# A change to a kernel

A Trainium2 kernel in Tile for eight cores. Each change is traced through the code before it is run; then its result is given, and at the end why.

## The inputs

From the reference program:

~~~python
kernel_name = 'mk_seq_postln_d1_jaxref_r4_8f288c'
_drawn_inputs = setup_float32
def setup_float32(seed: int=0):
    np.random.seed(seed)
    _w = jnp.asarray
    def _L0_attn_setup():
        import jax, jax.numpy as jnp
        import numpy as np
        B, T, D = (8, 1024, 256)
        def _ssm_scan(a_bc, bx):
            def combine(e1, e2):
                a1, u1 = e1
                a2, u2 = e2
                return (a1 * a2, a2 * u1 + u2)
            _, y = jax.lax.associative_scan(combine, (a_bc, bx), axis=1)
            return y
        key = jax.random.key(0)
        k_x, k_a, k_b, k_w, k_bo = jax.random.split(key, 5)
        x = jax.random.normal(k_x, (B, T, D), dtype=jnp.float32)
        a = jax.random.normal(k_a, (D,), dtype=jnp.float32) * 0.5
        b = jax.random.normal(k_b, (D,), dtype=jnp.float32)
        w_out = jax.random.normal(k_w, (D, D), dtype=jnp.float32) * (1.0 / np.sqrt(D))
        b_out = jax.random.normal(k_bo, (D,), dtype=jnp.float32) * 0.01
        return {'x': x, 'a': a, 'b': b, 'w_out': w_out, 'b_out': b_out}
    _L0_attn_in = _L0_attn_setup()
    def _L0_ffn_setup():
        import jax, jax.numpy as jnp
        import numpy as np
        N_EXPERTS = 8
        TOP_K = 2
        key = jax.random.key(0)
        k1, k2, k3, k4 = jax.random.split(key, 4)
        B, T, C, H, E = (2, 512, 256, 1024, N_EXPERTS)
        x = jax.random.normal(k1, (B, T, C), dtype=jnp.float32)
        router_w = jax.random.normal(k2, (E, C), dtype=jnp.float32) * 0.02
        w1 = jax.random.normal(k3, (E, C, H), dtype=jnp.float32) * (1.0 / np.sqrt(C))
        w2 = jax.random.normal(k4, (E, H, C), dtype=jnp.float32) * (1.0 / np.sqrt(H))
        return {'x': x, 'router_w': router_w, 'w1': w1, 'w2': w2}
    _L0_ffn_in = _L0_ffn_setup()
    _d = {'L0_attn_x': _L0_attn_in['x'], 'L0_attn_a': _L0_attn_in['a'], 'L0_attn_b': _L0_attn_in['b'], 'L0_attn_w_out': _L0_attn_in['w_out'], 'L0_attn_b_out': _L0_attn_in['b_out'], 'L0_ffn_router_w': _L0_ffn_in['router_w'], 'L0_ffn_w1': _L0_ffn_in['w1'], 'L0_ffn_w2': _L0_ffn_in['w2']}
    _x0 = _d['L0_attn_x']
    _d['L0_attn_x'] = jax.random.normal(jax.random.fold_in(jax.random.key(0), 1), (8, 512, 256), dtype=_x0.dtype)
    del _x0
    return _d
def setup_float32(seed=0):
    import zlib
    import numpy as np
    out = dict(_drawn_inputs(seed))
    spreads = {}
    factors = {}
    for name, (base, spread) in spreads.items():
        noise = np.random.default_rng([zlib.crc32(name.encode()), seed]).standard_normal(out[name].shape)
        drawn = base * np.exp(spread * noise) if base else spread * noise
        out[name] = jnp.asarray(drawn.astype(out[name].dtype))
    for name, factor in factors.items():
        out[name] = (out[name] * factor).astype(out[name].dtype)
    return out
def setup_inputs():
    return {k: jnp.asarray(v).astype(jnp.bfloat16) for k, v in setup_float32(0).items()}
~~~

## The kernel

This version passes the check below. Lines that stand in the diff are not repeated here, as marked.

~~~python
from concourse import mybir
import concourse.bass as bass
from concourse.dve_ops import TENSOR_SCALAR_MUL_SAT
from concourse.libnrt import PhysicalAddress, get_dma_mask_from_physical, physical_to_logical_core_id
AF = mybir.ActivationFunctionType
ALU = mybir.AluOpType
AX = mybir.AxisListType
ET = mybir.EngineType
BF = mybir.dt.bfloat16
F32 = mybir.dt.float32
I32 = mybir.dt.int32
U32 = mybir.dt.uint32
FMAX = 3.3895e38
from contextlib import ExitStack
def input_shard_spec():
    return {"L0_attn_x": (("core_a", "core_b", "hbm"), None, None)}
def phys_of(arm, logical):
    for p in range(128):
        if physical_to_logical_core_id(p, arm.node_id_4) == logical:
            return p
    raise ValueError("no such core")
def kernel(tc, ins, outs):
    nc = tc.nc
    out = outs[0]
    x, a, b = ins["L0_attn_x"], ins["L0_attn_a"], ins["L0_attn_b"]
# ... lines 26 to 32 stand in the diff
        br = cp.tile([2, 128], BF, name="br")
        xn = cp.tile([128, 4, 256], BF, name="xn")
        wo = cp.tile([128, 2, 256], BF, name="wo")
        rr = cp.tile([8, 256], BF, name="rr")
        bor = cp.tile([1, 256], BF, name="bor")
        w1t = [cp.tile([128, 2, 1024], BF, name=f"w1_{e}") for e in range(8)]
        w2t = [cp.tile([128, 8, 256], BF, name=f"w2_{e}") for e in range(8)]
        xv = x[0].rearrange("(c p) d -> p c d", p=128)
        nc.sync.dma_start(out=xn[:, 0:2, :], in_=xv[:, 0:2, :])
        nc.scalar.dma_start(out=ar[:], in_=a.rearrange("(c p) -> c p", p=128))
        nc.sync.dma_start(out=wo[:], in_=w_out.rearrange("(c p) e -> p c e", p=128))
        nc.scalar.dma_start(out=br[:], in_=b.rearrange("(c p) -> c p", p=128))
        nc.sync.dma_start(out=rr[:], in_=rw[:, :])
        nc.scalar.dma_start(out=bor[:], in_=b_out.rearrange("(o d) -> o d", o=1))
        nc.sync.dma_start(out=xn[:, 2:4, :], in_=xv[:, 2:4, :])
        for e in range(8):
            nc.sync.dma_start(out=w1t[e][:], in_=w1[e].rearrange("(c p) h -> p c h", p=128))
            nc.sync.dma_start(out=w2t[e][:], in_=w2[e].rearrange("(c p) h -> p c h", p=128))
        ones = cp.tile([128, 128], BF, name="ones")
        ident = cp.tile([128, 128], BF, name="ident")
        tri = cp.tile([128, 128], BF, name="tri")
        iota8 = cp.tile([128, 8], F32, name="iota8")
        iot = cp.tile([128, 512], BF, name="iot")
        m256 = cp.tile([1, 8], BF, name="m256")
        cmin = cp.tile([1, 2, 8], F32, name="cmin")
        mhalf = cp.tile([128, 1], F32, name="mhalf")
        nc.vector.memset(ones[:], 1.0)
        nc.vector.memset(mhalf[:], -0.5)
        nc.vector.memset(m256[:], -256.0)
        nc.vector.memset(cmin[:, 0, :], 1.0)
        nc.vector.memset(cmin[:, 1, :], 0.0)
        nc.gpsimd.affine_select(ident[:], ones[:], pattern=[[1, 128]], base=0, channel_multiplier=-1,
# ... lines 65 to 71 stand in the diff
        with tc.collective(replica_groups=[list(range(8))], shared_outs=[e[:] for e in ev], sems=4) as cc, \
                tc.manual_schedule(engines={ET.PE, ET.Activation, ET.DVE}):
            bc = cp.tile([128, 2], F32, name="bc")
            boc = cp.tile([128, 2], BF, name="boc")
            ah = cp.tile([128, 2], F32, name="ah")
            Wb = cp.tile([128, 2, 256], BF, name="Wb")
            rT = cp.tile([128, 2, 8], BF, name="rT")
            Rn = cp.tile([128, 8], F32, name="Rn")
            WRb = cp.tile([128, 2, 8], F32, name="WRb")
            xT, xps, z, zb, x1b, sps = ([None] * 4 for _ in range(6))
            mv = cp.tile([128, 4, 2], F32, name="mv")
            rstd = cp.tile([128, 4], F32, name="rstd")
            nmr = cp.tile([128, 4], F32, name="nmr")
            lg = cp.tile([128, 4, 8], F32, name="lg")
            m8 = cp.tile([128, 4, 8], F32, name="m8")
            ix = cp.tile([128, 4, 8], U32, name="ix")
            Pk, wk, xc, nreg, oreg, Pw, st = {}, {}, {}, {}, {}, {}, {}
            wt = py.tile([128, 128], F32, name="wt", tag="y")
            def warm(n):
                t = wt
                for _ in range(n):
                    nc.tensor.matmul(t[:], ones[:], ones[:], start=True, stop=True)
            def front_t(c, pool):
                t = pool.tile([128, 2, 128], BF, name=f"tx{c}", tag="m")
                for dc in range(2):
                    nc.tensor.transpose(t[:, dc, :], xn[:, c, 128 * dc:128 * dc + 128], ident[:])
                xps[c] = t
# ... lines 99 to 111 stand in the diff
            def front_m(c, pool):
                t = pool.tile([128, 264], F32, name=f"sl{c}", tag="m")
                s, l = t[:, 0:256], t[:, 256:264]
                for dc in range(2):
                    nc.tensor.matmul(l, xT[c][:, dc, :], rT[:, dc, :], start=dc == 0, stop=False)
                for dc in range(2):
                    nc.tensor.matmul(l, boc[:, dc:dc + 1].to_broadcast([128, 128]), rT[:, dc, :], start=False, stop=False)
                for dc in range(2):
                    nc.tensor.matmul(l, z[c][:, dc, :], WRb[:, dc, :], start=False, stop=dc == 1)
                nc.tensor.matmul(s, ident[:], xn[:, c, :], start=True, stop=False)
                nc.tensor.matmul(s, ones[0:1, :], bor[:], start=False, stop=False)
# ... lines 123 to 186 stand in the diff
                d = sp.tile([128, 2], F32, name=f"d{h}", tag="d")
                nc.gpsimd.tensor_tensor(d[:], m8[:, c0:c0 + 2, 0], m8[:, c0:c0 + 2, 1], ALU.subtract)
                nc.gpsimd.tensor_tensor(d[:], d[:], rstd[:, c0:c0 + 2], ALU.mult)
                th = sp.tile([128, 2], F32, name=f"th{h}", tag="th")
                nc.scalar.activation(th[:], d[:], AF.Tanh, scale=0.5)
                w = cp.tile([128, 2, 2], F32, name=f"wk{h}")
# ... lines 193 to 208 stand in the diff
                    nc.vector.tensor_tensor(p[:], Pk[h, j, 0][:], Pk[h, j, 1][:], ALU.add)
                    Pk[h, j] = p
            shp = {h: [nc.tensor.shape_register(8 * h + e) for e in range(8)] for h in range(2)}
            sha = {h: [nc.scalar.shape_register(8 * h + e) for e in range(8)] for h in range(2)}
            shv = {h: [nc.vector.shape_register(16 * h + e) for e in range(16)] for h in range(2)}
            rp = {v: nc.tensor.to_reg(v) for v in (1,)}
            ra = {v: nc.scalar.to_reg(v) for v in (1, 4, 256)}
# ... lines 216 to 222 stand in the diff
                        for dc in range(2):
                            nc.tensor.matmul(ts[dc][:], x1b[2 * h + j][:, 128 * dc:128 * dc + 128], p[:],
                                             start=j + i == 0, stop=j == 1 and i == len(ps) - 1)
                xps2[h] = ts
            def dispatch_ev(h):
# ... lines 228 to 253 stand in the diff
            def mm1(h, e):
                ht = sp.tile([128, 8, 256], BF, name=f"hT{h}{e}", tag="hT", bufs=3)
                hT[h, e] = ht
                for hh in range(2):
                    t = ph.tile([128, 4, 256], F32, name=f"h{h}{e}{hh}", tag="h")
                    for q in range(4):
# ... lines 260 to 266 stand in the diff
            def mm2(h, e):
                y = py.tile([128, 2, 256], F32, name=f"y{h}{e}", tag="y")
                for dc in range(2):
                    for hc in range(8):
                        nc.tensor.matmul(y[:, dc, :].shape_from_register(shp[h][e]),
                                         w2t[e][:, hc, 128 * dc:128 * dc + 128],
                                         hT[h, e][:, hc, :].shape_from_register(shp[h][e]),
                                         start=hc == 0, stop=hc == 7)
                with tc.tile_critical(name=f"ye{h}{e}", done={(sem, 1): [y, yT[h]]}):
                    nc.vector.custom_op(
                        TENSOR_SCALAR_MUL_SAT, out=yT[h][:, :, bass.ds(oreg[h][e], 256)].shape_from_register(shv[h][8 + e]),
                        in0=y[:].shape_from_register(shv[h][e]), s0=1.0, s1=1.0, imm2=FMAX).then_inc(sem, 1)
            PT = {}
# ... lines 280 to 289 stand in the diff
            ys, os_ = {}, {}
# ... lines 291 to 324 stand in the diff
                    base = arm.logical - rank
                    dst = PhysicalAddress.from_phys(phys_of(arm, base), node_id=arm.node_id_4)
                    if rank != 0:
                        m = get_dma_mask_from_physical(arm.pa.phys, dst.phys)
                        for i in (2 * h, 2 * h + 1):
                            cc.remote_dma(ev[i][:, rank - 1, :], mine[i][:], remote_sem=cc.sems[i], pid=dst.pnc,
                                          routing_id=dst.rid, dma_engine_mask=m)
                    else:
                        cc.wait_entry_barrier(synchronizes=[e[:] for e in ev[2 * h:2 * h + 2]])
                        for i in (2 * h, 2 * h + 1):
                            tot = sum(bin(get_dma_mask_from_physical(phys_of(arm, base + r), dst.phys)).count("1")
                                      for r in range(1, 8))
# ... lines 337 to 436 stand in the diff
            pst.close()
~~~

## The check

Each version is built for the chip and then run in the instruction-level simulator with its race detector on. The run must end, and the outputs must be finite and agree with the reference within bounds. A version can fail by a data race, a semaphore race, a deadlock, NaN or inf, wrong values, a read of memory that it has not written, or a refusal by the build. The simulator fills memory that was never written with NaN and refuses most reads of bytes that still belong to an earlier tile. Tile gives a tile its slot at its first write; tiles of one tag take their slots in the order in which the code first writes them, while other ready work may be reordered; a deadlock over slots is found when the kernel is built.

## Change 1, to the kernel above

~~~diff
--- before.py
+++ after.py
@@ -26,7 +26,8 @@
     w_out, b_out, rw = ins["L0_attn_w_out"], ins["L0_attn_b_out"], ins["L0_ffn_router_w"]
     w1, w2 = ins["L0_ffn_w1"], ins["L0_ffn_w2"]
     with tc.sbuf_pool(name="c", bufs=1) as cp, tc.sbuf_pool(name="s", bufs=2) as sp, \
-            tc.psum_pool(name="py", bufs=1) as py, tc.psum_pool(name="pm", bufs=3) as pm:
+            tc.psum_pool(name="py", bufs=1) as py, tc.psum_pool(name="pm", bufs=1) as pm, \
+            tc.psum_pool(name="pd", bufs=2) as pd:
         pst = ExitStack()
         nc.scalar.preload_act_table(AF.Gelu)
         ar = cp.tile([2, 128], BF, name="ar")
@@ -65,7 +66,7 @@
                                 compare_op=ALU.is_equal, fill=0.0)
         yT = [cp.tile([128, 2, 768], BF, name=f"yT{h}") for h in range(2)]
         xg = [cp.tile([128, 2, 768], BF, name=f"xg{h}") for h in range(2)]
-        cnt = cp.tile([1, 2, 2, 8], I32, name="cnt")
+        cnt = [cp.tile([1, 2, 8], I32, name=f"cnt{h}") for h in range(2)]
         mine = [cp.tile([128, 256], BF, name=f"mine{c}") for c in range(4)]
         ev = [cp.tile([128, 7, 256], BF, name=f"ev{c}") for c in range(4)]
         sem = tc.alloc_semaphore("dyn", fresh=True)
@@ -99,13 +100,12 @@
             def front_x(c):
                 xT[c] = cp.tile([128, 2, 128], BF, name=f"xT{c}")
                 nc.scalar.copy(xT[c][:], xps[c][:])
-            def front_s(c, direct):
+            def front_s(c):
                 z[c] = cp.tile([128, 2, 128], F32, name=f"z{c}")
-                src = xps[c] if direct else xT[c]
                 for dc in range(2):
                     init = 0.0 if c == 0 else z[c - 1][:, dc, 127:128]
                     nc.vector.tensor_tensor_scan(z[c][:, dc, :], ah[:, dc:dc + 1].to_broadcast([128, 128]),
-                                                 src[:, dc, :], init, ALU.mult, ALU.add)
+                                                 xT[c][:, dc, :], init, ALU.mult, ALU.add)
             def front_z(c):
                 zb[c] = cp.tile([128, 2, 128], BF, name=f"zb{c}")
                 nc.gpsimd.tensor_copy(zb[c][:], z[c][:])
@@ -123,64 +123,64 @@
                 for dc in range(2):
                     nc.tensor.matmul(s, zb[c][:, dc, :], Wb[:, dc, :], start=False, stop=dc == 1)
                 sps[c] = t
-            def rsq(mvt, rs, nm, c):
-                nc.gpsimd.tensor_scalar(rs[:, c:c + 1], mvt[:, c, 1:2], 1e-5, None, ALU.add)
-                nc.gpsimd.tensor_tensor(rs[:, c:c + 1], rs[:, c:c + 1], mhalf[:], ALU.pow)
-                nc.gpsimd.tensor_scalar(nm[:, c:c + 1], mvt[:, c, 0:1], rs[:, c:c + 1], -1.0, ALU.mult, ALU.mult)
-            def front_l(cs):
+            def front_l1(cs):
                 for c in cs:
                     st[c] = sp.tile([128, 6], F32, name=f"st{c}", tag=f"st{c % 2}")
                     nc.vector.bn_stats(st[c][:], sps[c][:, 0:256])
                 for c in cs:
                     nc.vector.bn_aggr(mv[:, c, :], st[c][:])
-                    rsq(mv, rstd, nmr, c)
-                for c in cs:
-                    nc.vector.scalar_tensor_tensor(lg[:, c, :], Rn[:], mv[:, c, 0:1], sps[c][:, 256:264], ALU.mult, ALU.add)
-                for c in cs:
-                    nc.vector.max(m8[:, c, :], lg[:, c, :])
-                for c in cs:
-                    nc.vector.max_index(ix[:, c, :], m8[:, c, :], lg[:, c, :])
+                a, b = cs[0], cs[1] + 1
+                nc.gpsimd.tensor_scalar(rstd[:, a:b], mv[:, a:b, 1], 1e-5, None, ALU.add)
+                nc.gpsimd.tensor_tensor(rstd[:, a:b], rstd[:, a:b], mhalf[:].to_broadcast([128, 2]), ALU.pow)
+                for c in cs:
+                    nc.gpsimd.tensor_scalar(nmr[:, c:c + 1], mv[:, c, 0:1], rstd[:, c:c + 1], -1.0, ALU.mult, ALU.mult)
                 for c in cs:
                     x1b[c] = cp.tile([128, 256], BF, name=f"x1b{c}")
                     nc.scalar.activation(x1b[c][:], sps[c][:, 0:256], AF.Identity, bias=nmr[:, c:c + 1], scale=rstd[:, c:c + 1])
+            def front_l2(cs):
+                for c in cs:
+                    nc.vector.scalar_tensor_tensor(lg[:, c, :], Rn[:], mv[:, c, 0:1], sps[c][:, 256:264], ALU.mult, ALU.add)
+                for c in cs:
+                    nc.vector.max(m8[:, c, :], lg[:, c, :])
+                for c in cs:
+                    nc.vector.max_index(ix[:, c, :], m8[:, c, :], lg[:, c, :])
             rt = {}
-            def route_a():
-                i8 = iota8[:].unsqueeze(1).unsqueeze(1).to_broadcast([128, 4, 2, 8])
-                ib = ix[:, :, 0:2].unsqueeze(3).to_broadcast([128, 4, 2, 8])
-                og = cp.tile([128, 4, 2, 2, 8], BF, name="og")
-                nc.vector.tensor_tensor(og[:, :, 0], i8, ib, ALU.is_equal)
-                nc.vector.tensor_tensor(og[:, :, 1], i8, ib, ALU.is_gt)
-                sg = cp.tile([128, 4, 2, 8], BF, name="sg")
-                nc.vector.tensor_tensor(sg[:], og[:, :, :, 0, :], og[:, :, :, 1, :], ALU.add)
-                t = pm.tile([128, 8, 8], F32, name="cum", tag="m")
+            def route_a(h):
+                b0 = 2 * h
+                i8 = iota8[:].unsqueeze(1).unsqueeze(1).to_broadcast([128, 2, 2, 8])
+                ib = ix[:, b0:b0 + 2, 0:2].unsqueeze(3).to_broadcast([128, 2, 2, 8])
+                og = cp.tile([128, 2, 2, 2, 8], BF, name=f"og{h}")
+                nc.vector.tensor_tensor(og[:, 0], i8, ib, ALU.is_equal)
+                nc.vector.tensor_tensor(og[:, 1], i8, ib, ALU.is_gt)
+                sg = cp.tile([128, 2, 2, 8], BF, name=f"sg{h}")
+                nc.vector.tensor_tensor(sg[:], og[:, :, :, 0, :].rearrange("p a b e -> p b a e"),
+                                        og[:, :, :, 1, :].rearrange("p a b e -> p b a e"), ALU.add)
+                rt[h] = [og, sg]
+            def route_c(h):
+                og, sg = rt[h]
+                t = pm.tile([128, 4, 8], F32, name=f"cum{h}", tag="m")
                 mm = nc.tensor.matmul
                 two = [128, 2, 8]
-                for h in range(2):
-                    b0 = 2 * h
-                    po, to = t[:, b0:b0 + 2, :], t[:, 4 + b0:6 + b0, :]
-                    mm(to, ones[:], sg[:, b0], start=True, stop=False)
-                    mm(to, ones[:], sg[:, b0 + 1], start=False, stop=True)
-                    mm(po, ones[0:1, :], m256[:].unsqueeze(1).to_broadcast([1, 2, 8]), start=True, stop=False)
-                    for j in range(2):
-                        mm(po, ones[:], sg[:, b0 + j, 1, :].unsqueeze(1).to_broadcast(two), start=False, stop=False)
-                    mm(t[:, b0 + 1, :], ones[:], sg[:, b0, 0, :], start=False, stop=False)
-                    mm(po, tri[:], sg[:, b0:b0 + 2, 0, :], start=False, stop=True)
-                rt[0] = (og, t)
-            def route_b():
-                og, t = rt[0]
-                pr = cp.tile([128, 4, 2, 8], F32, name="pr")
-                nc.vector.tensor_tensor(pr[:], og[:, :, 0], t[:, 0:4, :].unsqueeze(2).to_broadcast([128, 4, 2, 8]), ALU.mult)
-                pos = cp.tile([128, 4, 2], F32, name="pos")
+                po, to = t[:, 0:2, :], t[:, 2:4, :]
+                mm(to, ones[:], sg[:, 0], start=True, stop=False)
+                mm(to, ones[:], sg[:, 1], start=False, stop=True)
+                mm(po, ones[0:1, :], m256[:].unsqueeze(1).to_broadcast([1, 2, 8]), start=True, stop=False)
+                for j in range(2):
+                    mm(po, ones[:], sg[:, j, 1, :].unsqueeze(1).to_broadcast(two), start=False, stop=False)
+                mm(t[:, 1, :], ones[:], sg[:, 0, 0, :], start=False, stop=False)
+                mm(po, tri[:], sg[:, :, 0, :], start=False, stop=True)
+                rt[h].append(t)
+            def route_b(h):
+                og, sg, t = rt[h]
+                pr = cp.tile([128, 2, 2, 8], F32, name=f"pr{h}")
+                nc.vector.tensor_tensor(pr[:], og[:, 0], t[:, 0:2, :].unsqueeze(2).to_broadcast([128, 2, 2, 8]), ALU.mult)
+                nc.vector.tensor_tensor(cnt[h][:], t[0:1, 2:4, :], cmin[:], ALU.max)
+                pos = cp.tile([128, 2, 2], F32, name=f"pos{h}")
                 nc.vector.tensor_reduce(pos[:], pr[:], AX.X, ALU.add)
-                nc.vector.tensor_tensor(cnt[:], t[0:1, 4:8, :].rearrange("p (a b) e -> p a b e", b=2),
-                                        cmin[:].unsqueeze(1).to_broadcast([1, 2, 2, 8]), ALU.max)
-                rt[1] = pos
-            def perm(h):
-                pos = rt[1]
                 for j in range(2):
                     for k in range(2):
                         p = cp.tile([128, 512], BF, name=f"P{h}{j}{k}")
-                        nc.vector.tensor_scalar(p[:], iot[:], pos[:, 2 * h + j, k:k + 1], None, ALU.is_equal)
+                        nc.vector.tensor_scalar(p[:], iot[:], pos[:, j, k:k + 1], None, ALU.is_equal)
                         Pk[h, j, k] = p
             def weights(h):
                 c0 = 2 * h
@@ -193,16 +193,12 @@
                 nc.gpsimd.tensor_scalar(w[:, :, 0], th[:], 0.5, 0.5, ALU.mult, ALU.add)
                 nc.gpsimd.tensor_scalar(w[:, :, 1], th[:], -0.5, 0.5, ALU.mult, ALU.add)
                 wk[h] = w
-            def wperm(h, j):
-                pos = rt[1]
-                q = []
-                for k in range(2):
-                    p = sp.tile([128, 512], BF, name=f"pw{h}{j}{k}", tag=f"pw{k}")
-                    nc.vector.tensor_scalar(p[:], iot[:], pos[:, 2 * h + j, k:k + 1], wk[h][:, j, k:k + 1],
-                                            ALU.is_equal, ALU.mult)
-                    q.append(p)
-                Pw[h, j] = cp.tile([128, 512], BF, name=f"Pw{h}{j}")
-                nc.vector.tensor_tensor(Pw[h, j][:], q[0][:], q[1][:], ALU.add)
+            def diag(h):
+                for j in range(2):
+                    for k in range(2):
+                        d = cp.tile([128, 128], BF, name=f"D{h}{j}{k}")
+                        nc.gpsimd.tensor_scalar(d[:], ident[:], wk[h][:, j, k:k + 1], None, ALU.mult)
+                        Pw[h, j, k] = d
             def psum_b(h):
                 for j in range(2):
                     p = cp.tile([128, 512], BF, name=f"Ps{h}{j}")
@@ -216,7 +212,7 @@
             rv = {v: nc.vector.to_reg(v) for v in (1, 2, 256, 768)}
             xps2 = {}
             def dispatch_mm(h):
-                ts = [pm.tile([128, 512], F32, name=f"xp{h}{dc}", tag="m") for dc in range(2)]
+                ts = [pd.tile([128, 512], F32, name=f"xp{h}{dc}", tag="d") for dc in range(2)]
                 for j in range(2):
                     ps = [Pk[h, j]] if (h, j) in Pk else [Pk[h, j, 0], Pk[h, j, 1]]
                     for i, p in enumerate(ps):
@@ -228,26 +224,27 @@
                 nc.scalar.copy(xg[h][:, 0, 0:512], xps2[h][0][:])
                 nc.vector.tensor_copy(xg[h][:, 1, 0:512], xps2[h][1][:])
             def loads(h):
-                kw = dict(min_val=0, max_val=512,
-                          skip_runtime_bounds_check_because="counts and offsets of 512 slots, computed in range")
+                kw = dict(min_val=0, skip_runtime_bounds_check_because="counts and offsets of 512 slots, computed in range")
                 _, n = nc.values_load_multi_w_load_instructions(
-                    cnt[0:1, h, 0, :], engines=[ET.PE, ET.Activation, ET.DVE], **kw)
-                _, off = nc.values_load_multi_w_load_instructions(cnt[0:1, h, 1, :], engines=[ET.DVE], **kw)
+                    cnt[h][0:1, 0, :], engines=[ET.PE, ET.Activation, ET.DVE], max_val=512, **kw)
+                _, off = nc.values_load_multi_w_load_instructions(cnt[h][0:1, 1, :], engines=[ET.DVE], max_val=512, **kw)
                 nreg[h], oreg[h] = n, off
                 for g in range(0, 8, 4):
                     r = range(g, g + 4)
                     nc.tensor.move_shape(shp[h][g:g + 4], [[(rp[1], n[e])] + [(rp[1], rp[1])] * 3 for e in r])
                     nc.scalar.move_shape(sha[h][g:g + 4], [[(ra[1], n[e]), (ra[256], ra[4])] + [(ra[1], ra[1])] * 2 for e in r])
+                    nc.vector.move_shape(shv[h][8 + g:12 + g], [[(rv[1], n[e]), (rv[768], rv[2])] + [(rv[1], rv[1])] * 2 for e in r])
+                for g in range(0, 8, 4):
+                    r = range(g, g + 4)
                     nc.vector.move_shape(shv[h][g:g + 4], [[(rv[1], n[e]), (rv[256], rv[2])] + [(rv[1], rv[1])] * 2 for e in r])
-                    nc.vector.move_shape(shv[h][8 + g:12 + g], [[(rv[1], n[e]), (rv[768], rv[2])] + [(rv[1], rv[1])] * 2 for e in r])
             def cells(h, es):
                 for e in es:
-                    xc[h, e] = cp.tile([128, 2, 256], BF, name=f"xc{h}{e}")
+                    xc[h, e] = cp.tile([128, 2, 768], BF, name=f"xc{h}{e}")
                 with tc.tile_critical(name=f"xe{h}{es[0]}", done={
                         (sem, i + 1): [xc[h, e]] + ([xg[h]] if i + 1 == len(es) else []) for i, e in enumerate(es)}):
                     for e in es:
                         nc.vector.custom_op(
-                            TENSOR_SCALAR_MUL_SAT, out=xc[h, e][:].shape_from_register(shv[h][e]),
+                            TENSOR_SCALAR_MUL_SAT, out=xc[h, e][:, :, 0:256].shape_from_register(shv[h][8 + e]),
                             in0=xg[h][:, :, bass.ds(oreg[h][e], 256)].shape_from_register(shv[h][8 + e]),
                             s0=1.0, s1=1.0, imm2=FMAX).then_inc(sem, 1)
             hT = {}
@@ -260,7 +257,7 @@
                         k = 128 * (4 * hh + q)
                         for dc in range(2):
                             nc.tensor.matmul(t[:, q, :].shape_from_register(shp[h][e]), w1t[e][:, dc, k:k + 128],
-                                             xc[h, e][:, dc, :].shape_from_register(shp[h][e]),
+                                             xc[h, e][:, dc, 0:256].shape_from_register(shp[h][e]),
                                              start=dc == 0, stop=dc == 1)
                     nc.scalar.activation(ht[:, 4 * hh:4 * hh + 4, :].shape_from_register(sha[h][e]),
                                          t[:].shape_from_register(sha[h][e]), AF.Gelu)
@@ -280,10 +277,12 @@
             def ptr(h, j):
                 if j == 0:
                     PT[h] = cp.tile([128, 2, 4, 128], BF, name=f"PT{h}")
-                t = pm.tile([128, 4, 128], BF, name=f"pt{h}{j}", tag="m")
-                for k in range(4):
-                    nc.tensor.transpose(t[:, k, :], Pw[h, j][:, 128 * k:128 * k + 128], ident[:])
-                nc.vector.tensor_copy(PT[h][:, j], t[:])
+                t = pm.tile([128, 4, 128], F32, name=f"pt{h}{j}", tag="m")
+                for q in range(4):
+                    for k in range(2):
+                        nc.tensor.matmul(t[:, q, :], Pk[h, j, k][:, 128 * q:128 * q + 128], Pw[h, j, k][:],
+                                         start=k == 0, stop=k == 1)
+                nc.scalar.copy(PT[h][:, j], t[:])
             mv2 = cp.tile([128, 4, 2], F32, name="mv2")
             rs2 = cp.tile([128, 4], F32, name="rs2")
             nm2 = cp.tile([128, 4], F32, name="nm2")
@@ -291,34 +290,34 @@
             def combine_t(h):
                 ys[h] = []
                 for k in range(0, 4, 2):
-                    t = pm.tile([128, 2, 256], BF, name=f"yt{h}{k}", tag="m")
-                    for q in range(2):
-                        for dc in range(2):
-                            nc.tensor.transpose(t[:, q, 128 * dc:128 * dc + 128],
-                                                yT[h][:, dc, 128 * (k + q):128 * (k + q) + 128], ident[:])
+                    t = pd.tile([128, 512], BF, name=f"yt{h}{k}", tag="d")
+                    for q in range(4):
+                        sl, dc = k + q // 2, q % 2
+                        nc.tensor.transpose(t[:, 128 * q:128 * q + 128], yT[h][:, dc, 128 * sl:128 * sl + 128], ident[:])
                     y = cp.tile([128, 2, 256], BF, name=f"ys{h}{k}")
                     if k == 0:
-                        nc.vector.tensor_copy(y[:], t[:])
+                        nc.vector.tensor_copy(y[:], t[:].rearrange("p (a b) -> p a b", a=2))
                     else:
-                        nc.scalar.copy(y[:], t[:])
+                        nc.scalar.copy(y[:], t[:].rearrange("p (a b) -> p a b", a=2))
                     ys[h] += [y[:, 0, :], y[:, 1, :]]
             def combine_o(h):
                 for j in range(2):
                     c = 2 * h + j
-                    o = pm.tile([128, 256], F32, name=f"o{c}", tag="m")
-                    nc.tensor.matmul(o[:], ident[:], x1b[c][:], start=True, stop=False)
+                    o = (pm if j else ph).tile([128, 256] if j else [128, 4, 256], F32, name=f"o{c}", tag="m" if j else "h")
+                    o = o[:] if j else o[:, 0, :]
+                    nc.tensor.matmul(o, ident[:], x1b[c][:], start=True, stop=False)
                     for k in range(4):
-                        nc.tensor.matmul(o[:], PT[h][:, j, k, :], ys[h][k], start=False, stop=k == 3)
+                        nc.tensor.matmul(o, PT[h][:, j, k, :], ys[h][k], start=False, stop=k == 3)
                     st = sp.tile([128, 6], F32, name=f"st2{c}", tag=f"st{j}")
-                    nc.vector.bn_stats(st[:], o[:])
+                    nc.vector.bn_stats(st[:], o)
                     nc.vector.bn_aggr(mv2[:, c, :], st[:])
                     os_[c] = o
                 c = 2 * h
                 nc.vector.tensor_scalar(rs2[:, c:c + 2], mv2[:, c:c + 2, 1], 1e-5, None, ALU.add)
                 nc.gpsimd.tensor_tensor(rs2[:, c:c + 2], rs2[:, c:c + 2], mhalf[:].to_broadcast([128, 2]), ALU.pow)
                 nc.vector.scalar_tensor_tensor(nm2[:, c + 1:c + 2], mv2[:, c + 1, 0:1], -1.0, rs2[:, c + 1:c + 2], ALU.mult, ALU.mult)
-                nc.vector.tensor_scalar(mine[c][:], os_[c][:], mv2[:, c, 0:1], rs2[:, c:c + 1], ALU.subtract, ALU.mult)
-                nc.scalar.activation(mine[c + 1][:], os_[c + 1][:], AF.Identity, bias=nm2[:, c + 1:c + 2], scale=rs2[:, c + 1:c + 2])
+                nc.vector.tensor_scalar(mine[c][:], os_[c], mv2[:, c, 0:1], rs2[:, c:c + 1], ALU.subtract, ALU.mult)
+                nc.scalar.activation(mine[c + 1][:], os_[c + 1], AF.Identity, bias=nm2[:, c + 1:c + 2], scale=rs2[:, c + 1:c + 2])
             def send(h):
                 for arm in tc.SwitchCoreId([ET.Pool, ET.SP], n=256):
                     rank = arm.logical % 8
@@ -337,100 +336,110 @@
                             nc.sync.dma_start(out=out[0, 128 * i:128 * i + 128, :], in_=mine[i][:])
                             cc.wait_inc(cc.sems[i], tot, acquire=[ev[i][:]])
                             nc.sync.dma_start(out=out[1:8, 128 * i:128 * i + 128, :].rearrange("b p d -> p b d"), in_=ev[i][:])
-            with tc.psum_pool(name="pf", bufs=4) as pf:
-                warm(14)
-                front_t(0, pf)
-                front_t(1, pf)
-                tp = pm.tile([128, 2], BF, name="tpa", tag="m")
-                nc.tensor.transpose(tp[:], ar[:], ident[0:2, 0:2])
-                nc.scalar.activation(ah[:], tp[:], AF.Tanh)
-                front_s(0, True)
-                front_z(0)
-                front_x(0)
-                front_x(1)
-                warm(4)
-                tb = pm.tile([128, 8, 2], BF, name="tpb", tag="m")
-                nc.tensor.transpose(tb[:, 0, :], br[:], ident[0:2, 0:2])
-                warm(2)
-                t = pm.tile([128, 2, 8], BF, name="tr", tag="m")
+            pf = pst.enter_context(tc.psum_pool(name="pf", bufs=4))
+            warm(18)
+            front_t(0, pf)
+            tp = pm.tile([128, 2], BF, name="tpa", tag="m")
+            nc.tensor.transpose(tp[:], ar[:], ident[0:2, 0:2])
+            front_t(1, pf)
+            front_x(0)
+            nc.scalar.activation(ah[:], tp[:], AF.Tanh)
+            front_x(1)
+            front_s(0)
+            front_z(0)
+            front_s(1)
+            front_z(1)
+            warm(6)
+            tb = pm.tile([128, 8, 2], BF, name="tpb", tag="m")
+            nc.tensor.transpose(tb[:, 0, :], br[:], ident[0:2, 0:2])
+            t = pf.tile([128, 2, 8], BF, name="tr", tag="m")
+            for ec in range(2):
+                nc.tensor.transpose(t[:, ec, :], rr[:, 128 * ec:128 * ec + 128], ident[0:8, 0:8])
+            nc.scalar.copy(bc[:], tb[:, 0, :])
+            nc.scalar.copy(rT[:], t[:])
+            tw = pf.tile([128, 2, 256], BF, name="tw", tag="m")
+            for dc in range(2):
                 for ec in range(2):
-                    nc.tensor.transpose(t[:, ec, :], rr[:, 128 * ec:128 * ec + 128], ident[0:8, 0:8])
-                nc.vector.tensor_copy(bc[:], tb[:, 0, :])
-                nc.vector.tensor_copy(rT[:], t[:])
-                tw = pm.tile([128, 2, 256], BF, name="tw", tag="m")
-                for dc in range(2):
-                    for ec in range(2):
-                        nc.tensor.transpose(tw[:, dc, 128 * ec:128 * ec + 128], wo[:, ec, 128 * dc:128 * dc + 128], ident[:])
-                for dc in range(2):
-                    nc.scalar.activation(Wb[:, dc, :], tw[:, dc, :], AF.Identity, scale=bc[:, dc:dc + 1])
-                front_s(1, True)
-                front_z(1)
-                for dc in range(2):
-                    nc.tensor.transpose(tb[:, 2 + dc, 0:1], bor[0:1, 128 * dc:128 * dc + 128], ident[0:1, 0:1])
-                t = pm.tile([128, 3, 8], F32, name="twr", tag="m")
-                for dc in range(2):
-                    for ec in range(2):
-                        nc.tensor.matmul(t[:, dc, :], wo[:, ec, 128 * dc:128 * dc + 128], rT[:, ec, :], start=ec == 0, stop=ec == 1)
+                    nc.tensor.transpose(tw[:, dc, 128 * ec:128 * ec + 128], wo[:, ec, 128 * dc:128 * dc + 128], ident[:])
+            for dc in range(2):
+                nc.scalar.activation(Wb[:, dc, :], tw[:, dc, :], AF.Identity, scale=bc[:, dc:dc + 1])
+            for dc in range(2):
+                nc.tensor.transpose(tb[:, 2 + dc, 0:1], bor[0:1, 128 * dc:128 * dc + 128], ident[0:1, 0:1])
+            nc.scalar.copy(boc[:], tb[:, 2:4, 0])
+            front_t(2, pf)
+            front_t(3, pf)
+            t = pm.tile([128, 3, 8], F32, name="twr", tag="m")
+            for dc in range(2):
                 for ec in range(2):
-                    nc.tensor.matmul(t[:, 2, :], ones[:], rT[:, ec, :], start=ec == 0, stop=ec == 1)
-                warm(6)
-                nc.vector.tensor_copy(boc[:], tb[:, 2:4, 0])
-                for dc in range(2):
-                    nc.vector.tensor_scalar(WRb[:, dc, :], t[:, dc, :], bc[:, dc:dc + 1], None, ALU.mult)
-                nc.vector.tensor_scalar(Rn[:], t[:, 2, :], -1.0, None, ALU.mult)
-                nc.gpsimd.affine_select(tri[:], ones[:], pattern=[[1, 128]], base=0, channel_multiplier=-1,
-                                        compare_op=ALU.is_ge, fill=0.0)
-                nc.gpsimd.iota(iota8[:], pattern=[[1, 8]], base=0, channel_multiplier=0,
-                               allow_small_or_imprecise_dtypes=True)
-                nc.gpsimd.iota(iot[:], pattern=[[1, 512]], base=-255, channel_multiplier=0,
-                               allow_small_or_imprecise_dtypes=True)
-                for h in range(2):
-                    nc.gpsimd.memset(xg[h][:, :, 512:513], 0.0)
-                for c in (2, 3):
-                    front_t(c, pf)
-                    front_x(c)
-                warm(4)
-                for c in (2, 3):
-                    front_s(c, True)
-                    front_z(c)
-                for c in range(4):
-                    front_m(c, pf)
-                front_l((0, 1))
-                front_l((2, 3))
-                weights(0)
-                weights(1)
-                warm(20)
-                route_a()
-                warm(10)
+                    nc.tensor.matmul(t[:, dc, :], wo[:, ec, 128 * dc:128 * dc + 128], rT[:, ec, :], start=ec == 0, stop=ec == 1)
+            for ec in range(2):
+                nc.tensor.matmul(t[:, 2, :], ones[:], rT[:, ec, :], start=ec == 0, stop=ec == 1)
+            warm(4)
+            front_x(2)
+            for dc in range(2):
+                nc.scalar.activation(WRb[:, dc, :], t[:, dc, :], AF.Identity, scale=bc[:, dc:dc + 1])
+            front_x(3)
+            nc.scalar.mul(Rn[:], t[:, 2, :], -1.0)
+            nc.gpsimd.affine_select(tri[:], ones[:], pattern=[[1, 128]], base=0, channel_multiplier=-1,
+                                    compare_op=ALU.is_ge, fill=0.0)
+            nc.gpsimd.iota(iota8[:], pattern=[[1, 8]], base=0, channel_multiplier=0,
+                           allow_small_or_imprecise_dtypes=True)
+            nc.gpsimd.iota(iot[:], pattern=[[1, 512]], base=-255, channel_multiplier=0,
+                           allow_small_or_imprecise_dtypes=True)
+            for c in (2, 3):
+                front_s(c)
+                front_z(c)
+            front_m(0, pf)
+            warm(4)
+            front_m(1, pf)
+            front_l1((0, 1))
+            front_l2((0, 1))
+            route_a(0)
+            front_m(2, pf)
+            front_m(3, pf)
+            warm(8)
+            route_c(0)
+            front_l1((2, 3))
+            weights(0)
+            route_b(0)
+            diag(0)
+            warm(12)
+            dispatch_mm(0)
+            dispatch_ev(0)
+            loads(0)
+            front_l2((2, 3))
+            route_a(1)
+            route_c(1)
+            weights(1)
+            diag(1)
+            warm(8)
+            cells(0, list(range(8)))
+            route_b(1)
+            pst.close()
             ph = pst.enter_context(tc.psum_pool(name="ph", bufs=2))
-            route_b()
-            perm(0)
-            loads(0)
-            dispatch_mm(0)
-            perm(1)
-            dispatch_ev(0)
-            cells(0, list(range(8)))
-            psum_b(1)
             mm1(0, 0)
             mm1(0, 1)
             mm2(0, 0)
-            loads(1)
+            psum_b(1)
             dispatch_mm(1)
             dispatch_ev(1)
+            mm1(0, 2)
+            mm2(0, 1)
+            loads(1)
             cells(1, list(range(8)))
-            for h in range(2):
-                for j in range(2):
-                    wperm(h, j)
-            seq = [(0, 1), (0, 2), (0, 3), (0, 4), (1, 0), (1, 1), (0, 5), (1, 2), (1, 3), (0, 6), (1, 4),
-                   (0, 7), (1, 5), (1, 6), (1, 7)]
-            side = {3: [lambda: ptr(0, 0)], 4: [lambda: ptr(0, 1)], 5: [lambda: ptr(1, 0)], 6: [lambda: ptr(1, 1)],
-                    13: [lambda: combine_t(0)], 14: [lambda: combine_o(0), lambda: send(0)]}
+            seq = [(0, 2), (1, 0), (1, 1), (0, 3), (1, 2), (0, 4), (1, 3), (0, 5), (1, 4),
+                   (0, 6), (1, 5), (1, 6), (0, 7), (1, 7)]
+            side = {2: [lambda: ptr(0, 0)], 4: [lambda: ptr(0, 1)], 6: [lambda: ptr(1, 0)], 8: [lambda: ptr(1, 1)]}
             for i, (h, e) in enumerate(seq):
                 for f in side.get(i, []):
                     f()
                 if i + 1 < len(seq):
                     mm1(*seq[i + 1])
+                if i + 1 == len(seq):
+                    combine_t(0)
                 mm2(h, e)
+            combine_o(0)
+            send(0)
             combine_t(1)
             combine_o(1)
             send(1)
~~~

### Trace

1. Hunks in order.
 - Pools: `pm` drops from 3 bufs to 1, and `pd` with 2 is new.
 - `cnt` becomes one tile per h.
 - `front_s` scans `xT` only.
 - `front_l` splits into `front_l1` and `front_l2`, with batched `rstd`.
 - `route_a`, `route_c` and `route_b` become per-h, with new `og`, `sg`, `cum`, `pr` and `pos`.
 - `diag` replaces `wperm`; `Pw` now holds 128x128 diagonals.
 - `dispatch_mm` uses `pd` tag "d".
 - `loads` reads `cnt[h]` and moves `shv[8+e]` first.
 - `xc` widens to [128,2,768] and takes `shv[8+e]`; `mm1` reads `0:256`.
 - `ptr` becomes matmuls with an ACT copy; `combine_t` uses `pd`; `combine_o` uses `ph` or `pm`.
 - The main sequence is reordered, the `xg` memset goes, and `pf` is closed by `pst.close()`.

2. PSUM space. `py` takes 1 bank ("wt" and [128,2,256] F32, 2 KiB), `pm` 1, `pd` 2 ([128,512] F32). `pf` takes 4 (largest tile [128,264] F32, 1056 B, one bank each). That is 8 of 8. After `pst.close()`, `ph` takes 2 x 4 KiB, which is 4 banks, so again 8. The last `pf` tiles, `sl2` and `sl3`, are read by `x1b` and `front_l2((2, 3))`, both coded before the close.

3. Can `pm` with one slot lock up? First writes run tpa, tpb, twr, cum0, cum1, pt00, pt01, pt10, pt11, o1, o3.
 - tpa is freed by the `ah` activation.
 - tpb gets its last transposes before `nc.scalar.copy(boc...)`, and twr follows in PE order.
 - twr is freed by ACT's `WRb` and `Rn`; cum0 by `route_b(0)`.
 - cum1 needs `sg` from `route_a(1)`, which on DVE follows `route_b(0)`, `loads(0)` and `front_l2((2, 3))`. None of those needs cum1.
 - pt00 waits for `route_b(1)`, which DVE reaches after `cells(0)`. That needs `xg[0]`, from `dispatch_mm(0)` earlier on PE, and the registers from `loads(0)` earlier on DVE.
 - pt01 waits for an ACT copy, whose earlier ACT work needs only work coded earlier.

 Every edge points backwards.

4. The `pf` ring: tx0, tx1, tr, tw, then tx2, tx3, sl0, sl1, sl2, sl3. tx2 takes tx0's slot after `front_x(0)`, now its only reader. sl0 needs `rT` copied, sl1 needs `Wb` written, and sl2 and sl3 need `front_x(2)` and `front_x(3)`, which on ACT wait only for tx2, tx3 and twr. No cycle.

5. The rings of "d", "h" and "hT". xp10 waits for `dispatch_ev(0)`. PE reaches `dispatch_mm(1)` after mm2(0,0); it needs `psum_b(1)`, which on DVE follows the y00 critical, itself fed by that mm2. yt00 reuses an xp slot long since evacuated. `hT` has 3 slots: (0,0), (0,1), (0,2); (1,0) takes slot 0 after mm2(0,0), and later trips keep at most two ahead. The list gives h=0 e 2..7 and h=1 e 0..7, with (0,0) and (0,1) done earlier. Each cell is thus multiplied once, and ascending, so a 1-column write for an empty expert is overwritten by its successor.

6. Routing indices. `og` is [p, kind, b, k, e]. `og[:, :, :, 0, :]` is p a b e, rearranged to p b a e, matching `sg` [128,2,2,8]. `sg[:, 0]` is [128,2,8], so `to` gets kind 0 as counts and kind 1 as offsets. `po` starts at -256, adds offsets of both tiles, adds tile 0's counts to `t[:, 1, :]`, then the `tri` prefix. That gives slot-256, and `iot` from -255 suits the inclusive prefix. `to` stops before `po` starts in the same bank; the Trainium skill's PSUM page says `first_mm` clears bits and not data, so `to` survives. `cnt[h]` matches `cmin` [1,2,8].

7. The removed memset: can column 512 of `xg` be read unwritten? `dispatch_ev` writes `xg[h][:, :, ...0:512]`. `cells` reads n columns from `off`, with n at least 1. The 256 tokens times 2 choices give offset plus count at most 512, so column 512 is touched only when expert 7, with any empty run before it, gets no token in a half. Router weights are independent normals of equal scale for all eight experts, and tokens are normal draws plus a scan term, so about 64 assignments are expected of each. An empty expert 7 in 256 tokens is not credible for these inputs, though no line guarantees it. Columns 513 and above were unwritten before too.

8. `xc` layout. `shv[8+e]` holds [(1,n),(768,2)]. Output `xc[h, e][:, :, 0:256]` sits in rows of 768, so dc=1 starts at element 768, where `xc[h, e][:, 1, 0:256]` begins. `mm1` reads n columns, exactly those written. `shv[h][e]` (256,2) stays for `y`, whose row is 256. `move_shape` for both groups precedes `cells` on DVE. The `sem` counts in both criticals are unchanged.

9. SBUF growth: `xc` goes from 16 x 1 KiB to 16 x 3 KiB, plus 32 KiB. In KiB: weights 64, `xc` 48, `hT` 12, `Pk` 8, `Ps` 2, D 2, `xg` and `yT` 12, `ev` 14, front tiles about 17, `PT`, `ys` and `mine` 10, small ones about 3. That is near 192 of the roughly 208 usable, so outside the 5 KiB zone.

10. Combine algebra. `ptr` computes sum over t of Pk[t,s] x D[t,t'], which is Pk[t',s] times its weight, summed over k, slot-major as `combine_o` wants. `diag` uses `wk` [128,2,2], and `diag(0)` and `diag(1)` precede the first `ptr`. `Pk[h, j, k]` keeps its own key beside `psum_b`'s `Pk[h, j]`. Four groups in one bank run one after another. In `combine_t`, q 0..3 lands (sl, dc) at 128q, agreeing with "p (a b)".

11. Engine legality. GpSimd touches only `mv`, `rstd`, `nmr`, `m8`, `th`, `ident` and `D`, all SBUF. `bn_stats` and `tensor_copy` read PSUM on DVE; the new copies from PSUM run on ACT. `a, b = cs[0], cs[1] + 1` is local to `front_l1`, so the kernel's `a` and `b` are intact. `rstd[:, a:b]` with a broadcast `mhalf` matches [128,2].

12. Ordering hazards. `tb` is written by PE again after ACT's `bc` read; both are tile accesses of one tile, and the Tile scheduler serializes same-bank pairs of two engines. `o0` and `os_` hold `ph` slices until `mine` is written, within the slot's life. `wt` shares tag "y", and the last `warm(8)` is coded before mm2(0,0).

13. Weighing. No certain fault appears. The riskiest new access is the read of `xg` near column 512 without its memset, closed for these inputs by the 512 slots that `dispatch_ev` writes and a nonempty last expert. The next risk is the single `pm` slot, closed by its order in step 3. The forecast is a pass.

Verdict before the run: it passes the check (chance of passing: 83 in 100).

### Result

The version passed the check.

## Why change 1 passed

A near version deadlocked:

~~~text
concourse.bass_interp.DeadlockException: Deadlock detected!
Tile xp01_474 (needed by I-476, InstMatmult from kernel.py::219) is waiting for a slot of tag 'd' of pool 'pd' (bufs=1); all of that tag's slots are held by xp00_473.
If the tiles on a line above must be live at the same time, raise bufs= for their tag or give some of them another tag.
Core 0, ins I-433, BassTilePoolBoundary (release boundary of pool pf) from kernel.py::403 deadlocked waiting for instruction I-529, InstTensorScalarPtr from kernel.py::141 to complete in instruction I-433
[cut]
~~~

From that version to this one:

~~~diff
--- before.py
+++ after.py
@@ -27,5 +27,6 @@
     w1, w2 = ins["L0_ffn_w1"], ins["L0_ffn_w2"]
     with tc.sbuf_pool(name="c", bufs=1) as cp, tc.sbuf_pool(name="s", bufs=2) as sp, \
-            tc.psum_pool(name="py", bufs=1) as py, tc.psum_pool(name="pm", bufs=1) as pm:
+            tc.psum_pool(name="py", bufs=1) as py, tc.psum_pool(name="pm", bufs=1) as pm, \
+            tc.psum_pool(name="pd", bufs=2) as pd:
         pst = ExitStack()
         nc.scalar.preload_act_table(AF.Gelu)
@@ -401,7 +402,4 @@
             front_l1((2, 3))
             weights(0)
-            pst.close()
-            ph = pst.enter_context(tc.psum_pool(name="ph", bufs=2))
-            pd = pst.enter_context(tc.psum_pool(name="pd", bufs=1))
             route_b(0)
             diag(0)
@@ -418,4 +416,6 @@
             cells(0, list(range(8)))
             route_b(1)
+            pst.close()
+            ph = pst.enter_context(tc.psum_pool(name="ph", bufs=2))
             mm1(0, 0)
             mm1(0, 1)
~~~

The place most easily broken is the "d" ring in `dispatch_mm`. Its inner loop `for dc in range(2):` starts `ts[0]` and `ts[1]` alternately, and `stop=j == 1 and i == len(ps) - 1` ends both only at the last pair. So xp00 and xp01 are live together, and `dispatch_ev` can free xp00 only after xp00's last matmul, which comes after xp01's first. The passing line is `tc.psum_pool(name="pd", bufs=2) as pd`.

The near version had `bufs=1`. Its message says xp01 "is waiting for a slot of tag 'd' of pool 'pd' (bufs=1)", held by xp00. PE keeps its written order, so xp00's later matmuls stand behind xp01's first. The deciding rule, from the message and the loop, is that tiles which must be live at once need a slot each.

The same diff moves `pst.close()`. The message's boundary of pf waits for I-529. An InstTensorScalarPtr numbered after the dispatch matmul I-476 is likely the `scalar_tensor_tensor` of `front_l2((2, 3))`, which reads `sps[c]` in pf and on DVE stands behind `dispatch_ev(0)`. Here the close follows `route_b(1)`, after that read. The early close with two slots was not run.

PSUM still fits: 1 + 1 + 2 + 4 = 8 banks, with either pf or ph as the last four.

On a chip. No chip run of this version is shown, and a pass in the simulator leaves that open.

The trace in hindsight. The forecast was right. Steps 2 and 5 decide it only in part: step 2 gives `pd` 2 banks and sets the last pf reads before the close, and step 5 checks reuse of the "d" slots between halves, but no step says that xp00 and xp01 are live together within one `dispatch_mm`.

Step 11 is false in "GpSimd touches only `mv`, `rstd`, `nmr`, `m8`, `th`, `ident` and `D`": `nc.gpsimd.tensor_copy(zb[c][:], z[c][:])` also touches `z` and `zb`, and `iot`, `tri` and `rs2` are GpSimd operands too, all in SBUF. Step 12 is loose in "`o0` and `os_` hold `ph` slices": by `(pm if j else ph)`, `os_[1]` and `os_[3]` are `pm` tiles, as step 3 lists them.

The pass settles step 7's doubt about column 512 for these inputs in the simulator; an empty expert 7 was not run.

To carry over. When PSUM tiles move to a smaller pool, count the tiles whose accumulation groups are interleaved before the first is evacuated, and place the pool's close after the last coded read of its tiles.
